# A change to a kernel

A Trainium2 kernel in raw Bass. Each change is traced through the code before it is run; then its result is given, and at the end why.

## The inputs

From the reference program:

~~~python
kernel_name = 'mk_adj_preln_d2_adj_r2_777e24'
~~~

The reference program's inputs, by name, type and shape:

~~~text
x: float32 [128, 128, 512]
adj: float32 [128, 128]
L0_gnn_W_lang: float32 [512, 512]
L0_gnn_W_grav: float32 [512, 512]
L0_gnn_W_V: float32 [512, 512]
L0_gnn_W_O: float32 [512, 512]
L0_gnn_gate_logit: float32 []
L0_gnn_log_sigma: float32 []
L1_gnn_bias: float32 [512]
~~~

## The kernel

This version passes the check below. Parts that the changes do not touch are left out, as marked.

~~~python
from contextlib import ExitStack
import concourse.bass as bass
from concourse import mybir
ALU = mybir.AluOpType
ACT = mybir.ActivationFunctionType
AX = mybir.AxisListType
F32 = mybir.dt.float32
F32R = mybir.dt.float32r
P = 128
GB = 4
SLOTS = 3
BANKS = 4
EPS_LN = 1e-5
EPS = 1e-8
def gnn_pair(nc, x, adj, w_lang, w_grav, w_v, w_o, gate_logit, log_sigma, bias, out):
    B, N, D = x.shape
    assert N == P and B % GB == 0 and D % P == 0 and D <= 512 and D // P == GB
    C = D // P
    NG = B // GB
    TRI = [(a, c) for a in range(C) for c in range(a + 1)]
    SUM, DIFF, SQ, DIFF4, VAR_IN, NEG_MEAN, VAR_BETWEEN, VAR, RSTD, SHIFT = range(10)
    LN_STEPS = 10
    LAST_STEPS = 7
    RN_STEPS = 2
    blk = {ac: n for n, ac in enumerate(TRI)}
    G_USES = 2 * C
    SETUP = C
    PER = G_USES + GB + 2 * GB + GB
    def first_use(i):
        return SETUP + GB + PER * i
    HI_PER = G_USES + 2 * GB
    def first_hi(i):
        return SETUP + GB + HI_PER * i + (C if not isinstance(i, int) or i else 0)
    x_g = x.rearrange("(g b) n d -> g n b d", b=GB)
    out_g = out.rearrange("(g b) n d -> g b n d", b=GB)
    with ExitStack() as ctx:
        def sb(name, shape, dt=F32):
            return ctx.enter_context(nc.sbuf_tensor(name, shape, dt))
        def sem(name):
            return ctx.enter_context(nc.semaphore(name))
        x_ring = sb("x_ring", [P, SLOTS, GB, D])
        h = sb("h", [P, GB, D])
        hT = [sb(f"hT_{s}", [P, C, GB, P], F32R) for s in ("hi", "lo")]
        y = [sb(f"y_{s}", [P, C, GB, 2, P], F32R) for s in ("hi", "lo")]
        Lw = [sb(f"Lw_{s}", [P, 2, len(TRI), P], F32R) for s in ("hi", "lo")]
        MT = [sb(f"MT_{s}", [P, C, D], F32R) for s in ("hi", "lo")]
        v = [sb(f"v_{s}", [P, GB, D], F32R) for s in ("hi", "lo")]
        chain = sb("chain", [P, 3, GB, 2, P])
        P_sb, diag, A = (chain[:, n] for n in range(3))
        K = sb("K", [P, GB, P])
        KT = [sb(f"KT_{s}", [P, GB, P], F32R) for s in ("hi", "lo")]
        x2 = sb("x2", [P, GB, D])
        x_out = sb("x_out", [P, GB, D])
        h2f = sb("h2f", [P, GB, D])
        h2 = [sb(f"h2_{s}", [P, GB, D], F32R) for s in ("hi", "lo")]
# ... lines 56 to 61 left out
        A2 = [sb(f"A2_{s}", [P, P], F32R) for s in ("hi", "lo")]
# ... lines 63 to 73 left out
        sqc = sb("sqc", [P, GB])
        rn = sb("rn", [P, 2, GB])
        rn_lg = rn[:, :, :].rearrange("p l b -> p b l")
        rn_cols = sb("rn_cols", [P, P, GB])
        wr = sb("wr", [P, GB, 2])
        deg = sb("deg", [P, 4, GB, 2])
        raw_l = x2[:, :, :]
        raw_g = h2f[:, :, :]
        raw_v = x_ring[:, SLOTS - 1]
        raw_o = chain[:, 0:2].rearrange("p a b l m -> p (a b l m)").rearrange("p (c n) -> p c n", c=C)
        y_rows = [w[:, :, :, :, :].rearrange("p c b l m -> p (c b l m)").rearrange("p (q n) -> p q n", n=D)
                  for w in y]
        wl_parts = [w[:, 0:C] for w in y_rows]
# ... lines 87 to 89 left out
        rn_dram = nc.dram_tensor("rn_dram", [P, GB], F32).ap()
        ring = ctx.enter_context(nc.psum_tensor("ring", [P, BANKS, 512], F32))
        p_ps = ctx.enter_context(nc.psum_tensor("p_ps", [P, GB, 2, P], F32))
        r_ps = ctx.enter_context(nc.psum_tensor("r_ps", [P, GB, P], F32))
        kt_ps = ctx.enter_context(nc.psum_tensor("kt_ps", [P, GB, P], F32))
        def bank(use):
            return ring[:, use % BANKS]
        side = [p_ps[:, 0:2].rearrange("p b l m -> p (b l m)"), p_ps[:, 2:4].rearrange("p b l m -> p (b l m)"),
# ... lines 98 to 106 left out
        drained = sem("drained")
        hi_ready = sem("hi_ready")
        setup_mm = sem("setup_mm")
        t_done, g_done, p_done, v_done = sem("t_done"), sem("g_done"), sem("p_done"), sem("v_done")
        pt_done, r_done, kt_done, kv_done, l1_done = (
            sem("pt_done"), sem("r_done"), sem("kt_done"), sem("kv_done"), sem("l1_done"))
        h_ready = sem("h_ready")
# ... lines 114 to 123 left out
        deg_step = sem("deg_step")
        k_ready = sem("k_ready")
        kt_split = sem("kt_split")
        h2_split = sem("h2_split")
        ln1_step, ln2_step = sem("ln1_step"), sem("ln2_step")
        h2_split_dve = sem("h2_split_dve")
        ln2_last = sem("ln2_last")
        ln2_rstd = sem("ln2_rstd")
        h2_done = sem("h2_done")
        x2b_ready = sem("x2b_ready")
        diag_ready = sem("diag_ready")
        rn_step = sem("rn_step")
        def passes(hi_lo_lhs, hi_lo_rhs):
            return [(hi_lo_lhs[0], hi_lo_rhs[0]), (hi_lo_lhs[0], hi_lo_rhs[1]), (hi_lo_lhs[1], hi_lo_rhs[0])]
        def wait_for(eng, sem, count):
            if not isinstance(count, int) or count > 0:
                eng.wait_ge(sem, count)
        block = ctx.enter_context(nc.Block())
        @block.sync
        def _(sp):
            def load_x(g):
                sp.dma_start(x_ring[:, bass.ds(g % SLOTS, 1)].rearrange("p s b d -> p (s b) d"),
                             x_g[bass.ds(g, 1)].rearrange("g n b d -> (g n) b d")).then_inc(x_loaded, 16)
            def store_out(g, use):
                for b in range(GB):
                    sp.wait_ge(drained, use + b + 1)
                    sp.dma_start(out_g[bass.ds(g, 1), b].rearrange("g n d -> (g n) d"),
                                 x_out[:, b]).then_inc(out_stored, 16)
            def spread_norms(g):
                sp.wait_ge(rn_step, RN_STEPS * g + 1)
                sp.dma_start(rn_dram, rn[:, 0]).then_inc(rn_stored, 16)
                sp.wait_ge(rn_stored, 16 * g + 16)
                sp.dma_start(rn_cols[:, :, :], rn_dram.unsqueeze(0).to_broadcast([P, P, GB])).then_inc(rn_spread, 16)
            def iteration(i, load=True, store=True, after=True):
                if load:
                    sp.wait_ge(x_loaded, 16 * i + 32)
                    if store:
                        sp.wait_ge(drained, first_use(i) + G_USES + GB)
                    else:
                        sp.wait_ge(w_split, 3 * C)
                    load_x(i + 2)
                if after:
                    spread_norms(i)
                if store:
                    store_out(i - 1, first_use(i) + PER - GB * (1 if after else 2))
            w_rows = w_lang.rearrange("(c p) n -> p c n", p=P)
            for c in range(C):
                sp.dma_start(raw_l[:, c], w_rows[:, c]).then_inc(w_loaded[f"l{c}"], 16)
            sp.dma_start(raw_g, w_grav.rearrange("(c p) n -> p c n", p=P)).then_inc(w_loaded["g"], 16)
            load_x(0)
            sp.dma_start(raw_o, w_o.rearrange("(c p) n -> p c n", p=P)).then_inc(w_loaded["o"], 16)
            sp.dma_start(raw_v, w_v.rearrange("(c p) n -> p c n", p=P)).then_inc(w_loaded["v"], 16)
            sp.wait_ge(x_loaded, 16)
            load_x(1)
            iteration(0, store=False)
            iteration(1)
            with sp.Fori(2, NG - 2) as i:
                iteration(i)
            iteration(NG - 2, load=False)
            iteration(NG - 1, load=False, after=False)
            store_out(NG - 1, first_use(NG))
            sp.wait_ge(out_stored, 16 * GB * NG)
        @block.gpsimd
        def _(pool):
            pool.memset(ident[:, :], 0.0).then_inc(ident_set, 1)
            pool.memset(diag_of[:, :, :], 0.0).then_inc(ident_set, 1)
            pool.memset(off_diag[:, :], 1.0).then_inc(ident_set, 1)
# ... lines 191 to 197 left out
            def std_factors(g, bn, bn_done, t, step):
                pool.wait_ge(bn_done, GB * (g + 1))
                pool.tensor_tensor(t[:, SUM], bn[:, :, 1], bn[:, :, 4], ALU.add).then_inc(step, 1)
                pool.tensor_tensor(t[:, DIFF], bn[:, :, 1], bn[:, :, 4], ALU.subtract).then_inc(step, 1)
                pool.tensor_tensor(t[:, SQ], bn[:, :, 2], bn[:, :, 5], ALU.add).then_inc(step, 1)
                pool.wait_ge(step, LN_STEPS * g + 3)
                pool.tensor_tensor(t[:, DIFF4], t[:, DIFF], quarter[:, :], ALU.mult).then_inc(step, 1)
                pool.tensor_scalar(t[:, VAR_IN], t[:, SQ], 1.0 / D, EPS_LN, ALU.mult, ALU.add).then_inc(step, 1)
                pool.tensor_scalar(t[:, NEG_MEAN], t[:, SUM], -0.5, None, ALU.mult).then_inc(step, 1)
                pool.wait_ge(step, LN_STEPS * g + 4)
                pool.tensor_tensor(t[:, VAR_BETWEEN], t[:, DIFF4], t[:, DIFF], ALU.mult).then_inc(step, 1)
                pool.wait_ge(step, LN_STEPS * g + 7)
                pool.tensor_tensor(t[:, VAR], t[:, VAR_BETWEEN], t[:, VAR_IN], ALU.add).then_inc(step, 1)
                pool.wait_ge(step, LN_STEPS * g + 8)
                pool.tensor_tensor(t[:, RSTD], t[:, VAR], neg_half[:, :], ALU.pow).then_inc(step, 1)
                pool.wait_ge(step, LN_STEPS * g + 9)
                pool.tensor_tensor(t[:, SHIFT], t[:, NEG_MEAN], t[:, RSTD], ALU.mult).then_inc(step, 1)
            def norm1(g):
                wait_for(pool, h_ready, GB * g)
                std_factors(g, bn1, bn1_done, ln1, ln1_step)
            def add_bias(g, b):
                if b == 0:
                    wait_for(pool, out_stored, 16 * GB * g)
                pool.wait_ge(bn2_done, GB * g + b + 1)
                pool.tensor_tensor(x_out[:, b], x2[:, b], bias_sb[:, :], ALU.add).then_inc(x2b_ready, 1)
            def norm2(g):
                std_factors(g, bn2, bn2_done, ln2, ln2_step)
            def h2_lo(g, b):
                pool.wait_ge(h2_hi, GB * g + b + 1)
                pool.tensor_tensor(h2[1][:, b], h2f[:, b], h2[0][:, b].bitcast(F32), ALU.subtract)\
                    .then_inc(h2_split, 1)
            def diagonal(g):
                pool.wait_ge(p_copied, 2 * g + 2)
                wait_for(pool, sq_ready, 2 * g)
                select = diag_of[:, :, :].rearrange("p l m -> p (l m)").unsqueeze(1).to_broadcast([P, GB, 2 * P])
                pool.tensor_tensor(diag.rearrange("p b l m -> p b (l m)"),
                                   P_sb.rearrange("p b l m -> p b (l m)"), select, ALU.mult).then_inc(diag_ready, 1)
            def row_norms(g, steps):
                pool.wait_ge(sq_ready, 2 * g + steps)
                wait_for(pool, k_ready, g)
                pool.tensor_tensor(rn[:, 0], sqc[:, :], neg_half[:, :], ALU.pow).then_inc(rn_step, 1)
                pool.wait_ge(rn_step, RN_STEPS * g + 1)
                pool.tensor_tensor(wr[:, :, :], rn_lg, w8[:, :, :], ALU.mult).then_inc(rn_step, 1)
            def iteration(i, before=True, after=True):
                if after:
                    norm1(i + 1)
                if before:
                    for b in range(GB // 2):
                        add_bias(i - 1, b)
                    norm2(i - 1)
                if after:
                    diagonal(i)
                else:
                    row_norms(i, 3)
                if before:
                    for b in range(GB // 2, GB):
                        add_bias(i - 1, b)
                if after:
                    row_norms(i, 2)
                if before:
                    for b in range(GB):
                        h2_lo(i - 1, b)
# ... lines 260 to 268 left out
            def last_factors(q):
                b0, b1 = q * GB // 2, (q + 1) * GB // 2
                pool.wait_ge(ln2_last, LAST_STEPS * (q + 1))
                pool.tensor_tensor(ln2[:, RSTD, b0:b1], ln2[:, VAR, b0:b1], neg_half[:, b0:b1], ALU.pow)\
                    .then_inc(ln2_rstd, 1)
                pool.wait_ge(ln2_rstd, 2 * q + 1)
                pool.tensor_tensor(ln2[:, SHIFT, b0:b1], ln2[:, NEG_MEAN, b0:b1], ln2[:, RSTD, b0:b1], ALU.mult)\
                    .then_inc(ln2_rstd, 1)
# ... lines 277 to 282 left out
        @block.scalar
        def _(act):
            act.dma_start(gate, gate_logit.unsqueeze(0).to_broadcast([P, 1])).then_inc(consts_loaded, 16)
            act.dma_start(lsig, log_sigma.unsqueeze(0).to_broadcast([P, 1])).then_inc(consts_loaded, 16)
            act.dma_start(adj_sb[:, :], adj).then_inc(consts_loaded, 16)
            act.dma_start(bias_sb[:, :], bias.unsqueeze(0).to_broadcast([P, D])).then_inc(consts_loaded, 16)
            def apply_norm1(g, wait_free=True):
                act.wait_ge(ln1_step, LN_STEPS * (g + 1))
                if wait_free:
                    act.wait_ge(t_done, GB * g)
                for b in range(GB):
                    xb = x_ring[:, bass.ds(g % SLOTS, 1), b].rearrange("p s d -> p (s d)")
                    act.activation(h[:, b], xb, ACT.Relu, bias=ln1[:, SHIFT, b:b + 1],
                                   scale=ln1[:, RSTD, b:b + 1]).then_inc(h_ready, 1)
            def t_hi(g, b, n):
                act.wait_ge(t_done, GB * g + b + 1)
                act.activation(hT[0][:, :, b], bank(n).rearrange("p (c m) -> p c m", c=C), ACT.Copy)\
                   .then_inc(hi_ready, 1)
            def iteration(i, before=True, after=True):
                n = 0
                if before:
                    act.wait_ge(p_done, GB * i)
                for a in range(C):
                    for l in range(2):
                        act.wait_ge(g_done, G_USES * i + n + 1)
                        act.activation(y[0][:, a, :, l], bank(n).rearrange("p (b m) -> p b m", b=GB), ACT.Copy)\
                           .then_inc(hi_ready, 1)
                        n += 1
                        if not before and G_USES - C <= n < G_USES:
                            factor_hi(2 * (n - G_USES + C))
                            factor_hi(2 * (n - G_USES + C) + 1)
                        if before and n == 4:
                            w_g_K_g(i - 1)
                        if before and n == G_USES - 1:
                            kt_copy(i - 1)
                for c in range(C):
                    if not before:
                        act.wait_ge(setup_mm, 3 * C + c + 1)
                        act.activation(MT[0][:, c], bank(n), ACT.Copy).then_inc(hi_ready, 1)
                    n += 1
                if after:
                    apply_norm1(i + 1)
                if before:
                    act.wait_ge(s_ready, i)
                    act.wait_ge(diag_ready, i)
                for half in range(2):
                    act.wait_ge(p_done, GB * i + 2 * half + 2)
                    act.activation(P_sb[:, 2 * half:2 * half + 2], p_ps[:, 2 * half:2 * half + 2], ACT.Copy)\
                       .then_inc(p_copied, 1)
                if not after:
                    shift(i, 2)
                if before:
                    h2_full(i - 1, 0)
                    h2_full(i - 1, 1)
                    act.wait_ge(kv_done, GB * i)
                for b in range(GB):
                    if not after and b == 1:
                        exponentials(i)
                    act.wait_ge(v_done, GB * i + b + 1)
                    act.activation(v[0][:, b], bank(n), ACT.Copy).then_inc(hi_ready, 1)
                    n += 1
                    if after:
                        t_hi(i + 1, b, n)
                        n += 1
                    if not after and b == GB - 2:
                        w_g_K_g(i)
                    if before and b < 3:
                        for q in range(2 * b, 2 * b + 2):
                            (h2_full if b == 0 else h2_copy)(i - 1, q + 2 if b == 0 else q - 2)
                    if b == 0 and after:
                        shift(i, 1)
                if after:
                    exponentials(i)
            def h2_full(g, b, last=False):
                if last:
                    act.wait_ge(ln2_rstd, 2 * (1 + b // (GB // 2)))
                elif b == 0:
                    act.wait_ge(ln2_step, LN_STEPS * (g + 1))
                if b == 0:
                    wait_for(act, h2_split, GB * g)
                act.activation(h2f[:, b], x2[:, b], ACT.Relu, bias=ln2[:, SHIFT, b:b + 1],
                               scale=ln2[:, RSTD, b:b + 1]).then_inc(h2_done, 1)
            def h2_copy(g, b):
                act.wait_ge(h2_done, GB * g + b + 1)
                if b == 0:
                    wait_for(act, l1_done, GB * g)
                act.activation(h2[0][:, b], h2f[:, b], ACT.Copy).then_inc(h2_hi, 1)
            def shift(g, parts):
                act.wait_ge(sq_ready, 2 * g + parts)
                for b in range(GB):
                    e = act.activation(P_sb[:, b, 1], P_sb[:, b, 1], ACT.Identity, bias=sq[:, b, 1:2])
                e.then_inc(p_shifted, 1)
            def exponentials(g):
                act.wait_ge(s_ready, g + 1)
                act.activation(A[:, :, 1], A[:, :, 1], ACT.Exp, scale=inv_sig2).then_inc(exp_done, 1)
            def w_g_K_g(g):
                act.wait_ge(deg_step, 5 * g + 5)
                wait_for(act, kt_done, g)
                for b in range(GB):
                    e = act.activation(K[:, b], A[:, b, 1], ACT.Copy, scale=deg[:, 3, b, 1:2])
                e.then_inc(tg_ready, 1)
            def kt_copy(g):
                act.wait_ge(kt_done, g + 1)
                wait_for(act, kv_done, GB * g)
                act.activation(KT[0][:, :, :], kt_ps[:, :, :], ACT.Copy).then_inc(kt_hi, 1)
            def weight_hi(parts, raw, c, loaded):
                act.wait_ge(loaded, 16)
                act.activation(parts[0][:, c], raw[:, c], ACT.Copy).then_inc(w_hi, 1)
            def factor_hi(q):
                if q < C:
                    weight_hi(wv_parts, raw_v, q, w_loaded["v"])
                else:
                    act.wait_ge(setup_mm, 2 * C + q - C + 1)
                    act.activation(woT_parts[0][:, q - C], side[q - C], ACT.Copy).then_inc(side_hi, 1)
            def lw_hi(l, banks, done):
                for c in range(C):
                    act.wait_ge(setup_mm, C * l + c + 1)
                    for a in range(c, C):
                        e = act.activation(Lw[0][:, l, blk[a, c]], banks[c][:, (a - c) * P:(a - c + 1) * P],
                                           ACT.Copy, scale=0.5 if a == c else 1.0)
                    e.then_inc(done, 1)
            for c in range(C):
                weight_hi(wl_parts, raw_l, c, w_loaded[f"l{c}"])
            for c in range(C):
                weight_hi(wg_parts, raw_g, c, w_loaded["g"])
            lw_hi(0, [bank(c) for c in range(C)], hi_ready)
            act.wait_ge(consts_loaded, 16 * 4)
            act.activation(egate, gate, ACT.Exp, scale=-1.0).then_inc(exp_gate, 1)
            act.activation(sig, lsig, ACT.Exp).then_inc(exp_gate, 1)
            apply_norm1(0, wait_free=False)
            lw_hi(1, side, side_hi)
            for b in range(GB):
                t_hi(0, b, SETUP + b)
            act.wait_ge(a2_step, 1)
            act.activation(A2[0][:, :], adj2[:, :], ACT.Copy).then_inc(a2_hi, 1)
            iteration(0, before=False)
            iteration(1)
            with act.Fori(2, NG - 1) as i:
                iteration(i)
# ... lines 422 to 427 left out
        def _(dve):
            def part(t):
                return t.bitcast(F32)
            def lo(out, ps, hi, n_hi):
                dve.wait_ge(hi_ready, n_hi)
                return dve.tensor_tensor(out, ps, part(hi), ALU.subtract)
            def t_lo(b, n, n_hi):
                return lo(hT[1][:, :, b], bank(n).rearrange("p (c m) -> p c m", c=C), hT[0][:, :, b], n_hi)
            def x_stats(g, b0, b1):
                if b0 == 0:
                    dve.wait_ge(x_loaded, 16 * g + 16)
                    wait_for(dve, ln1_step, LN_STEPS * g)
                for b in range(b0, b1):
                    xb = x_ring[:, bass.ds(g % SLOTS, 1), b].rearrange("p s d -> p (s d)")
                    dve.bn_stats(bn1[:, b], xb).then_inc(bn1_done, 1)
            def similarities(g, last=False):
                if last:
                    dve.wait_ge(r_done, 1)
                else:
                    dve.wait_ge(rn_spread, 16 * g + 16)
                dve.wait_ge(s_ready, g + 1)
                by_col = r_ps[:, :, :] if last else rn_cols[:, :, :].rearrange("p m b -> p b m")
                dve.tensor_tensor(A[:, :, 0], A[:, :, 0], by_col, ALU.mult).then_inc(a_ready, 1)
            maskb = mask[:, :].unsqueeze(1).to_broadcast([P, GB, P])
            def mask_l(g):
                dve.wait_ge(a_ready, 3 * g + 1)
                dve.scalar_tensor_tensor(out=A[:, :, 0], in0=A[:, :, 0], scalar=0.0, in1=maskb,
                                         op0=ALU.max, op1=ALU.mult).then_inc(a_ready, 1)
            def mask_g(g):
                dve.wait_ge(exp_done, g + 1)
                dve.scalar_tensor_tensor(out=A[:, :, 1], in0=A[:, :, 1], scalar=1.0, in1=maskb,
                                         op0=ALU.min, op1=ALU.mult).then_inc(a_ready, 1)
            def row_factors(g):
                dve.wait_ge(a_ready, 3 * g + 3)
                dve.tensor_reduce(deg[:, 0], A, AX.X, ALU.add).then_inc(deg_step, 1)
                dve.wait_ge(deg_step, 5 * g + 1)
                dve.tensor_tensor(deg[:, 1], deg[:, 0], rn_lg, ALU.mult).then_inc(deg_step, 1)
                dve.wait_ge(deg_step, 5 * g + 2)
                dve.tensor_scalar(deg[:, 1], deg[:, 1], EPS, None, ALU.max).then_inc(deg_step, 1)
                dve.wait_ge(deg_step, 5 * g + 3)
                dve.reciprocal(deg[:, 2], deg[:, 1]).then_inc(deg_step, 1)
                dve.wait_ge(deg_step, 5 * g + 4)
                dve.wait_ge(rn_step, RN_STEPS * (g + 1))
                dve.tensor_tensor(deg[:, 3], deg[:, 2], wr[:, :, :], ALU.mult).then_inc(deg_step, 1)
            def combine(g):
                dve.wait_ge(tg_ready, g + 1)
                for b in range(GB):
                    e = dve.scalar_tensor_tensor(out=K[:, b], in0=A[:, b, 0], scalar=deg[:, 3, b, 0:1],
                                                 in1=K[:, b], op0=ALU.mult, op1=ALU.add)
                e.then_inc(k_ready, 1)
            def kt_lo(g):
                dve.wait_ge(kt_hi, g + 1)
                dve.tensor_tensor(KT[1][:, :, :], kt_ps[:, :, :], part(KT[0][:, :, :]), ALU.subtract).then_inc(kt_split, 1)
            def residual(g, n, use, last=False):
                wait_for(dve, h2_done, GB * g)
                wait_for(dve, x2b_ready, GB * g)
                def add(b):
                    xb = x_ring[:, bass.ds(g % SLOTS, 1), b].rearrange("p s d -> p (s d)")
                    dve.wait_ge(kv_done, GB * g + b + 1)
                    dve.tensor_tensor(x2[:, b], bank(n + b), xb, ALU.add).then_inc(drained, 1)
                def stats(b):
                    dve.wait_ge(drained, use + b + 1)
                    dve.bn_stats(bn2[:, b], x2[:, b]).then_inc(bn2_done, 1)
                if last:
                    for b in range(GB):
                        add(b)
                        stats(b)
                        if b % 2 == 1:
                            last_factors(b - 1, b + 1, b // 2 * LAST_STEPS)
                    return
                add(0)
                for b in range(1, GB):
                    add(b)
                    stats(b - 1)
                stats(GB - 1)
            def last_factors(b0, b1, before):
                t = [ln2[:, n, b0:b1] for n in range(LN_STEPS)]
                m0, m1, q0, q1 = (bn2[:, b0:b1, n] for n in (1, 4, 2, 5))
                dve.wait_ge(ln2_step, LN_STEPS * (NG - 1))
                dve.wait_ge(h2_done, GB * (NG - 1))
                dve.wait_ge(bn2_done, GB * (NG - 1) + b1)
                dve.tensor_tensor(t[SUM], m0, m1, ALU.add).then_inc(ln2_last, 1)
                dve.tensor_tensor(t[DIFF], m0, m1, ALU.subtract).then_inc(ln2_last, 1)
                dve.tensor_tensor(t[SQ], q0, q1, ALU.add).then_inc(ln2_last, 1)
                dve.wait_ge(ln2_last, before + 2)
# ... lines 513 to 520 left out
            def h2_lo(g, b):
                dve.wait_ge(h2_hi, GB * g + b + 1)
                dve.tensor_tensor(h2[1][:, b], h2f[:, b], part(h2[0][:, b]), ALU.subtract).then_inc(h2_split_dve, 1)
            def output(g, b, n):
                dve.wait_ge(l1_done, GB * g + b + 1)
                dve.wait_ge(x2b_ready, GB * g + b + 1)
                dve.tensor_tensor(x_out[:, b], bank(n), x_out[:, b], ALU.add).then_inc(drained, 1)
            def iteration(i, before=True, after=True):
                n = 0
                hi = first_hi(i)
                for a in range(C):
                    for l in range(2):
                        hi = hi + 1
                        lo(y[1][:, a, :, l], bank(n).rearrange("p (b m) -> p b m", b=GB), y[0][:, a, :, l], hi)\
                            .then_inc(drained, 1)
                        n += 1
                        if not before and G_USES - C <= n < G_USES:
                            factor_lo(2 * (n - G_USES + C))
                            factor_lo(2 * (n - G_USES + C) + 1)
                        if before and n == 1:
                            mask_g(i - 1)
                        if before and n == 2:
                            row_factors(i - 1)
                        if before and n == 4:
                            combine(i - 1)
                        if n == G_USES - 2:
                            if before and after:
                                x_stats(i + 1, 0, GB // 2)
                            if before:
                                kt_lo(i - 1)
                            if before and after:
                                x_stats(i + 1, GB // 2, GB)
                        if not before and n == G_USES:
                            x_stats(i + 1, 0, GB)
                if before:
                    residual(i - 1, n, first_use(i) + n)
                else:
                    for c in range(C):
                        hi += 1
                        lo(MT[1][:, c], bank(n + c), MT[0][:, c], hi).then_inc(drained, 1)
                n += GB
                if not after:
                    last_chain(i, n, hi)
                    return
                for b in range(GB):
                    hi = hi + 1
                    lo(v[1][:, b], bank(n), v[0][:, b], hi).then_inc(drained, 1)
                    n += 1
                    hi = hi + 1
                    t_lo(b, n, hi).then_inc(drained, 1 if before or b < GB - 1 else 1 + GB)
                    n += 1
                    if b == 0:
                        dve.wait_ge(diag_ready, i + 1)
                        wait_for(dve, rn_step, RN_STEPS * i)
                        wait_for(dve, p_shifted, i)
                        dve.tensor_reduce(sq[:, :, :], diag, AX.X, ALU.add).then_inc(sq_ready, 1)
                        dve.wait_ge(sq_ready, 2 * i + 1)
                        dve.tensor_scalar(sqc[:, :], sq[:, :, 0], EPS * EPS, None, ALU.max).then_inc(sq_ready, 1)
                    if b == 2:
                        sum_s(i)
                if before:
                    for b in range(GB - 1):
                        output(i - 1, b, n + b)
                similarities(i)
                if before:
                    output(i - 1, GB - 1, n + GB - 1)
                mask_l(i)
            def sum_s(g):
                dve.wait_ge(pt_done, g + 1)
                dve.tensor_tensor(A, p_ps[:, :, :, :], P_sb, ALU.add).then_inc(s_ready, 1)
            def last_chain(i, n, hi):
                select = diag_of[:, :, :].rearrange("p l m -> p (l m)").unsqueeze(1).to_broadcast([P, GB // 2, 2 * P])
                dve.wait_ge(rn_step, RN_STEPS * i)
# ... lines 594 to 604 left out
                def v_lo(b):
                    lo(v[1][:, b], bank(n + b), v[0][:, b], hi + b + 1).then_inc(drained, 1)
                v_lo(0)
                sum_s(i)
# ... lines 609 to 620 left out
            def weight_lo(parts, raw, c, n):
                dve.wait_ge(w_hi, n)
                dve.tensor_tensor(parts[1][:, c], raw[:, c], part(parts[0][:, c]), ALU.subtract).then_inc(w_split, 1)
            def factor_lo(q):
                if q < C:
                    weight_lo(wv_parts, raw_v, q, 2 * C + q + 1)
                else:
                    dve.wait_ge(side_hi, q + 1)
                    dve.tensor_tensor(woT_parts[1][:, q - C], side[q - C], part(woT_parts[0][:, q - C]),
                                      ALU.subtract).then_inc(side_split, 1)
            def lw_lo(l, banks, hi_done, done):
                for c in range(C):
                    dve.wait_ge(hi_done, c + 1)
                    for a in range(c, C):
                        e = dve.scalar_tensor_tensor(
                            out=Lw[1][:, l, blk[a, c]], in0=banks[c][:, (a - c) * P:(a - c + 1) * P],
                            scalar=0.5 if a == c else 1.0, in1=part(Lw[0][:, l, blk[a, c]]),
                            op0=ALU.mult, op1=ALU.subtract)
                    e.then_inc(done, 1)
# ... lines 640 to 659 left out
                dve.tensor_copy(w8[:, b], scal[:, 2:4]).then_inc(scalars, 1)
            lw_lo(1, side, side_hi, side_split)
            for b in range(GB):
                t_lo(b, SETUP + b, SETUP + b + 1).then_inc(drained, 1)
            dve.wait_ge(a2_hi, 1)
            dve.tensor_tensor(A2[1][:, :], adj2[:, :], part(A2[0][:, :]), ALU.subtract).then_inc(a2_step, 1)
            iteration(0, before=False)
            iteration(1)
            with dve.Fori(2, NG - 1) as i:
                iteration(i)
            iteration(NG - 1, after=False)
            g = NG - 1
            residual(g, 0, first_use(g) + PER - GB, last=True)
            h2_lo(g, 0)
            for b in range(1, GB):
                h2_lo(g, b)
                output(g, b - 1, b - 1)
            output(g, GB - 1, GB - 1)
        @block.tensor
        def _(pe):
            def free(use):
                wait_for(pe, drained, use - BANKS + 1)
            def transposes_h(g, b, n, use):
                pe.wait_ge(h_ready, GB * g + b + 1)
                free(use)
                for c in range(C):
                    mm = pe.transpose(bank(n)[:, c * P:(c + 1) * P], h[:, b, c * P:(c + 1) * P], ident[:, :])
                mm.then_inc(t_done, 1)
            def product(out, terms):
                for k, (lhsT, rhs) in enumerate(terms):
                    mm = pe.matmul(out, lhsT, rhs, start=(k == 0), stop=(k == len(terms) - 1))
                return mm
            def y_block(a, l, n, use):
                free(use)
                product(bank(n), [t for c in range(a + 1) for t in passes(
                    [w[:, l, blk[a, c]] for w in Lw],
                    [w[:, c].rearrange("p b m -> p (b m)") for w in hT])]).then_inc(g_done, 1)
            def transposes_K(g):
                pe.wait_ge(k_ready, g + 1)
                for b in range(GB):
                    mm = pe.transpose(kt_ps[:, b], K[:, b], ident[:, :])
                mm.then_inc(kt_done, 1)
            def k_v(g, b, n, use):
                free(use)
                product(bank(n), passes([w[:, b] for w in KT], [w[:, b] for w in v])).then_inc(kv_done, 1)
            def layer1(g, b, n, use, last=False):
                if last:
                    pe.wait_ge(h2_split_dve, b + 1)
                else:
                    pe.wait_ge(h2_split, GB * g + b + 1)
                free(use)
                product(bank(n), passes([w[:, :] for w in A2], [w[:, b] for w in h2])).then_inc(l1_done, 1)
            def transposes_rn(g):
                pe.wait_ge(rn_step, RN_STEPS * (g + 1))
                for b in range(GB):
                    mm = pe.transpose(r_ps[:, b], rn[:, 0, b:b + 1].to_broadcast([P, P]), ident[:, :])
                mm.then_inc(r_done, 1)
            def iteration(i, before=True, after=True):
                n, use = 0, first_use(i)
                for a in range(C):
                    for l in range(2):
                        y_block(a, l, n, use + n)
                        n += 1
                        if before and n == G_USES - 1:
                            transposes_K(i - 1)
                        if not before and n == 1:
                            pe.wait_ge(side_split, C)
                if before:
                    pe.wait_ge(kt_split, i)
                    for b in range(GB):
                        k_v(i - 1, b, n + b, use + n + b)
                else:
                    pe.wait_ge(w_split, 3 * C)
                    pe.wait_ge(side_split, 2 * C)
                    for c in range(C):
                        free(use + n + c)
                        product(bank(n + c), [t for e in range(C) for t in passes(
                            [w[:, e, c * P:(c + 1) * P] for w in wv_parts], [w[:, e] for w in woT_parts])])\
                            .then_inc(setup_mm, 1)
                n += GB
                pe.wait_ge(drained, use + G_USES)
                for b in range(GB):
                    product(p_ps[:, b].rearrange("p l m -> p (l m)"), [t for a in range(C) for t in passes(
                        [w[:, a, b] for w in hT],
                        [w[:, a, b].rearrange("p l m -> p (l m)") for w in y])]).then_inc(p_done, 1)
                if not before:
                    pe.wait_ge(drained, use + G_USES + C)
                for b in range(GB):
                    free(use + n)
                    product(bank(n), [t for c in range(C) for t in passes(
                        [w[:, c, b] for w in hT], [w[:, c] for w in MT])]).then_inc(v_done, 1)
                    n += 1
                    if b == (2 if after else 0):
                        pe.wait_ge(p_shifted, i + 1)
                        for k in range(2 * GB):
                            mm = pe.transpose(p_ps[:, k // 2, k % 2], P_sb[:, k // 2, k % 2], ident[:, :])
                        mm.then_inc(pt_done, 1)
                        if not after:
                            transposes_rn(i)
                    if after:
                        transposes_h(i + 1, b, n, use + n)
                        n += 1
                if before:
                    for b in range(GB):
                        if not after and b == GB // 2:
                            transposes_K(i)
                        layer1(i - 1, b, n + b, use + n + b)
            rows = [bank(c) for c in range(C)], side
            for l, parts in enumerate((wl_parts, wg_parts)):
                for e in range(C):
                    pe.wait_ge(w_split, C * l + e + 1)
                    for c in range(C):
                        for k, (lhsT, rhs) in enumerate(passes([w[:, e, c * P:(c + 1) * P] for w in parts],
                                                               [w[:, e, c * P:D] for w in parts])):
                            mm = pe.matmul(rows[l][c][:, 0:D - c * P], lhsT, rhs,
                                           start=(e == 0 and k == 0), stop=(e == C - 1 and k == 2))
                        if e == C - 1:
                            mm.then_inc(setup_mm, 1)
            pe.wait_ge(ident_ready, 4)
            for b in range(GB):
                transposes_h(0, b, SETUP + b, SETUP + b)
            pe.wait_ge(w_loaded["o"], 16)
            for c in range(C):
                pe.wait_ge(side_split, c + 1)
                for q in range(C):
                    mm = pe.transpose(side[c][:, q * P:(q + 1) * P], raw_o[:, q, c * P:(c + 1) * P], ident[:, :])
                mm.then_inc(setup_mm, 1)
            pe.wait_ge(drained, SETUP + GB)
            iteration(0, before=False)
            pe.wait_ge(a2_step, 2)
            iteration(1)
            with pe.Fori(2, NG - 1) as i:
                iteration(i)
            iteration(NG - 1, after=False)
            g = NG - 1
            use = first_use(g) + PER - GB
            pe.wait_ge(kt_split, NG)
            for b in range(GB):
                k_v(g, b, b, use + b)
            for b in range(GB):
                layer1(g, b, b, use + GB + b, last=True)
_INS = ["x", "adj", "L0_gnn_W_lang", "L0_gnn_W_grav", "L0_gnn_W_V", "L0_gnn_W_O",
        "L0_gnn_gate_logit", "L0_gnn_log_sigma", "L1_gnn_bias"]
def kernel(**inputs):
# ... lines 804 to 808 left out
    for name in _INS:
# ... lines 810 to 813 left out
        args.append(nc.dram_tensor(f"in_{name}", a.shape, mybir.dt.from_np(a.dtype), kind="ExternalInput").ap())
    out = nc.dram_tensor("out", arrays["in_x"].shape, F32, kind="ExternalOutput").ap()
# ... lines 816 to 819 left out
~~~

## The check

Each version is built for the chip and then run in the instruction-level simulator with its race detector on. The run must end, and the outputs must be finite and agree with the reference within bounds. A version can fail by a data race, a semaphore race, a deadlock, NaN or inf, wrong values, a read of memory that it has not written, or a refusal by the build. The simulator fills memory that was never written with NaN and refuses most reads of bytes that still belong to an earlier tile. The race detector takes semaphore waits and drains, with what follows from them, as order. Queue order serves between TensorE's matmuls and transposes, except in the row-tile case below; on another engine it does not order a compute instruction's write after an earlier compute instruction's read, whatever the distance. It also counts as data races, when nothing orders them, two engines on one PSUM bank and 32-partition quadrant, reads included; two matmuls from different row tiles of one tiling mode into one bank and quadrant; and two Pool instructions in which different Q7 cores both read or both write the same 16 partitions, the cores being counted from each operand's start partition. A wait on an engine's compute instruction covers its earlier compute instructions. Most reads of SBUF or PSUM bytes last written under another tensor's name are refused, padding included.

## Change 1, to the kernel above

~~~diff
--- before.py
+++ after.py
@@ -7,6 +7,7 @@
 F32 = mybir.dt.float32
 F32R = mybir.dt.float32r
 P = 128
+Q = 32
 GB = 4
 SLOTS = 3
 BANKS = 4
@@ -23,12 +24,15 @@
     LAST_STEPS = 7
     RN_STEPS = 2
     blk = {ac: n for n, ac in enumerate(TRI)}
+    NQ = P // Q
+    TURN = 16 * NQ * NQ
+    assert C == NQ
     G_USES = 2 * C
     SETUP = C
-    PER = G_USES + GB + 2 * GB + GB
+    PER = G_USES + GB + GB + GB
     def first_use(i):
         return SETUP + GB + PER * i
-    HI_PER = G_USES + 2 * GB
+    HI_PER = G_USES + GB
     def first_hi(i):
         return SETUP + GB + HI_PER * i + (C if not isinstance(i, int) or i else 0)
     x_g = x.rearrange("(g b) n d -> g n b d", b=GB)
@@ -77,6 +81,8 @@
         rn_cols = sb("rn_cols", [P, P, GB])
         wr = sb("wr", [P, GB, 2])
         deg = sb("deg", [P, 4, GB, 2])
+        h_turned = sb("h_turned", [P, NQ, C * GB * Q])
+        h_blocks = h2f[:, :, :].rearrange("p b d -> p (b d)").rearrange("p (j e) -> p j e", j=NQ)
         raw_l = x2[:, :, :]
         raw_g = h2f[:, :, :]
         raw_v = x_ring[:, SLOTS - 1]
@@ -127,6 +133,8 @@
         h2_split = sem("h2_split")
         ln1_step, ln2_step = sem("ln1_step"), sem("ln2_step")
         h2_split_dve = sem("h2_split_dve")
+        blocks_ready, turned = sem("blocks_ready"), sem("turned")
+        ht_hi, ht_lo = sem("ht_hi"), sem("ht_lo")
         ln2_last = sem("ln2_last")
         ln2_rstd = sem("ln2_rstd")
         h2_done = sem("h2_done")
@@ -138,6 +146,10 @@
         def wait_for(eng, sem, count):
             if not isinstance(count, int) or count > 0:
                 eng.wait_ge(sem, count)
+        def h_columns(b):
+            return h_turned[:, :, :].rearrange("p i (c b q) -> p c b i q", c=C, b=GB)[:, :, b]
+        def hT_columns(part, b):
+            return hT[part][:, :, b].rearrange("p c (i q) -> p c i q", q=Q)
         block = ctx.enter_context(nc.Block())
         @block.sync
         def _(sp):
@@ -154,7 +166,15 @@
                 sp.dma_start(rn_dram, rn[:, 0]).then_inc(rn_stored, 16)
                 sp.wait_ge(rn_stored, 16 * g + 16)
                 sp.dma_start(rn_cols[:, :, :], rn_dram.unsqueeze(0).to_broadcast([P, P, GB])).then_inc(rn_spread, 16)
+            def turn_h(g):
+                sp.wait_ge(blocks_ready, GB * g)
+                for i in range(NQ):
+                    for j in range(NQ):
+                        sp.dma_start(h_turned[j * Q:(j + 1) * Q, i], h_blocks[i * Q:(i + 1) * Q, j])\
+                          .then_inc(turned, 16)
             def iteration(i, load=True, store=True, after=True):
+                if after:
+                    turn_h(i + 1)
                 if load:
                     sp.wait_ge(x_loaded, 16 * i + 32)
                     if store:
@@ -165,7 +185,7 @@
                 if after:
                     spread_norms(i)
                 if store:
-                    store_out(i - 1, first_use(i) + PER - GB * (1 if after else 2))
+                    store_out(i - 1, first_use(i) + PER - GB)
             w_rows = w_lang.rearrange("(c p) n -> p c n", p=P)
             for c in range(C):
                 sp.dma_start(raw_l[:, c], w_rows[:, c]).then_inc(w_loaded[f"l{c}"], 16)
@@ -286,18 +306,26 @@
             act.dma_start(lsig, log_sigma.unsqueeze(0).to_broadcast([P, 1])).then_inc(consts_loaded, 16)
             act.dma_start(adj_sb[:, :], adj).then_inc(consts_loaded, 16)
             act.dma_start(bias_sb[:, :], bias.unsqueeze(0).to_broadcast([P, D])).then_inc(consts_loaded, 16)
-            def apply_norm1(g, wait_free=True):
-                act.wait_ge(ln1_step, LN_STEPS * (g + 1))
-                if wait_free:
-                    act.wait_ge(t_done, GB * g)
-                for b in range(GB):
+            def normalize(g, b0):
+                if b0 == 0:
+                    act.wait_ge(ln1_step, LN_STEPS * (g + 1))
+                    if isinstance(g, int) and g == 1:
+                        act.wait_ge(t_done, GB)
+                    elif not isinstance(g, int) or g > 1:
+                        act.wait_ge(blocks_ready, GB * (g - 1))
+                for b in range(b0, b0 + GB // 2):
                     xb = x_ring[:, bass.ds(g % SLOTS, 1), b].rearrange("p s d -> p (s d)")
                     act.activation(h[:, b], xb, ACT.Relu, bias=ln1[:, SHIFT, b:b + 1],
                                    scale=ln1[:, RSTD, b:b + 1]).then_inc(h_ready, 1)
-            def t_hi(g, b, n):
-                act.wait_ge(t_done, GB * g + b + 1)
+            def t_hi(b, n):
+                act.wait_ge(t_done, b + 1)
                 act.activation(hT[0][:, :, b], bank(n).rearrange("p (c m) -> p c m", c=C), ACT.Copy)\
                    .then_inc(hi_ready, 1)
+            def turned_hi(g, b):
+                if b == 0:
+                    act.wait_ge(turned, TURN * g)
+                act.wait_ge(v_done, GB * (g - 1) + b + 1)
+                act.activation(hT_columns(0, b), h_columns(b), ACT.Copy).then_inc(ht_hi, 1)
             def iteration(i, before=True, after=True):
                 n = 0
                 if before:
@@ -315,13 +343,13 @@
                             w_g_K_g(i - 1)
                         if before and n == G_USES - 1:
                             kt_copy(i - 1)
+                        if after and G_USES - 2 <= n < G_USES:
+                            normalize(i + 1, (n - G_USES + 2) * GB // 2)
                 for c in range(C):
                     if not before:
                         act.wait_ge(setup_mm, 3 * C + c + 1)
                         act.activation(MT[0][:, c], bank(n), ACT.Copy).then_inc(hi_ready, 1)
                     n += 1
-                if after:
-                    apply_norm1(i + 1)
                 if before:
                     act.wait_ge(s_ready, i)
                     act.wait_ge(diag_ready, i)
@@ -342,8 +370,7 @@
                     act.activation(v[0][:, b], bank(n), ACT.Copy).then_inc(hi_ready, 1)
                     n += 1
                     if after:
-                        t_hi(i + 1, b, n)
-                        n += 1
+                        turned_hi(i + 1, b)
                     if not after and b == GB - 2:
                         w_g_K_g(i)
                     if before and b < 3:
@@ -360,6 +387,7 @@
                     act.wait_ge(ln2_step, LN_STEPS * (g + 1))
                 if b == 0:
                     wait_for(act, h2_split, GB * g)
+                    act.wait_ge(turned, TURN * (min(g + 2, NG - 1) if isinstance(g, int) else g + 2))
                 act.activation(h2f[:, b], x2[:, b], ACT.Relu, bias=ln2[:, SHIFT, b:b + 1],
                                scale=ln2[:, RSTD, b:b + 1]).then_inc(h2_done, 1)
             def h2_copy(g, b):
@@ -409,10 +437,11 @@
             act.wait_ge(consts_loaded, 16 * 4)
             act.activation(egate, gate, ACT.Exp, scale=-1.0).then_inc(exp_gate, 1)
             act.activation(sig, lsig, ACT.Exp).then_inc(exp_gate, 1)
-            apply_norm1(0, wait_free=False)
+            normalize(0, 0)
+            normalize(0, GB // 2)
             lw_hi(1, side, side_hi)
             for b in range(GB):
-                t_hi(0, b, SETUP + b)
+                t_hi(b, SETUP + b)
             act.wait_ge(a2_step, 1)
             act.activation(A2[0][:, :], adj2[:, :], ACT.Copy).then_inc(a2_hi, 1)
             iteration(0, before=False)
@@ -440,6 +469,16 @@
                 for b in range(b0, b1):
                     xb = x_ring[:, bass.ds(g % SLOTS, 1), b].rearrange("p s d -> p (s d)")
                     dve.bn_stats(bn1[:, b], xb).then_inc(bn1_done, 1)
+            def turn_blocks(g, b):
+                if b == 0 and not (isinstance(g, int) and g < 3):
+                    dve.wait_ge(h2_split, GB * (g - 2))
+                dve.wait_ge(h_ready, GB * g + b + 1)
+                out = h_blocks.rearrange("p j (c b q) -> p c b j q", c=C, b=GB)[:, :, b]
+                dve.transpose(out, h[:, b].rearrange("p (c j q) -> p c j q", c=C, j=NQ)).then_inc(blocks_ready, 1)
+            def turned_lo(g, b):
+                dve.wait_ge(ht_hi, GB * (g - 1) + b + 1)
+                dve.tensor_tensor(hT_columns(1, b), h_columns(b), part(hT_columns(0, b)), ALU.subtract)\
+                   .then_inc(ht_lo, 1)
             def similarities(g, last=False):
                 if last:
                     dve.wait_ge(r_done, 1)
@@ -525,7 +564,7 @@
                 dve.wait_ge(l1_done, GB * g + b + 1)
                 dve.wait_ge(x2b_ready, GB * g + b + 1)
                 dve.tensor_tensor(x_out[:, b], bank(n), x_out[:, b], ALU.add).then_inc(drained, 1)
-            def iteration(i, before=True, after=True):
+            def iteration(i, before=True, after=True, stats=True):
                 n = 0
                 hi = first_hi(i)
                 for a in range(C):
@@ -543,15 +582,12 @@
                             row_factors(i - 1)
                         if before and n == 4:
                             combine(i - 1)
-                        if n == G_USES - 2:
-                            if before and after:
-                                x_stats(i + 1, 0, GB // 2)
-                            if before:
-                                kt_lo(i - 1)
-                            if before and after:
-                                x_stats(i + 1, GB // 2, GB)
-                        if not before and n == G_USES:
-                            x_stats(i + 1, 0, GB)
+                        if after and n >= G_USES - 1:
+                            turn_blocks(i + 1, 2 * (n - G_USES + 1))
+                        if before and n == G_USES - 1:
+                            kt_lo(i - 1)
+                        if after and n >= G_USES - 1:
+                            turn_blocks(i + 1, 2 * (n - G_USES + 1) + 1)
                 if before:
                     residual(i - 1, n, first_use(i) + n)
                 else:
@@ -564,11 +600,10 @@
                     return
                 for b in range(GB):
                     hi = hi + 1
-                    lo(v[1][:, b], bank(n), v[0][:, b], hi).then_inc(drained, 1)
+                    lo(v[1][:, b], bank(n), v[0][:, b], hi)\
+                        .then_inc(drained, 1 if before or b < GB - 1 else 1 + GB)
                     n += 1
-                    hi = hi + 1
-                    t_lo(b, n, hi).then_inc(drained, 1 if before or b < GB - 1 else 1 + GB)
-                    n += 1
+                    turned_lo(i + 1, b)
                     if b == 0:
                         dve.wait_ge(diag_ready, i + 1)
                         wait_for(dve, rn_step, RN_STEPS * i)
@@ -578,6 +613,8 @@
                         dve.tensor_scalar(sqc[:, :], sq[:, :, 0], EPS * EPS, None, ALU.max).then_inc(sq_ready, 1)
                     if b == 2:
                         sum_s(i)
+                    if stats and b >= 2:
+                        x_stats(i + 2, (b - 2) * GB // 2, (b - 1) * GB // 2)
                 if before:
                     for b in range(GB - 1):
                         output(i - 1, b, n + b)
@@ -663,10 +700,12 @@
                 t_lo(b, SETUP + b, SETUP + b + 1).then_inc(drained, 1)
             dve.wait_ge(a2_hi, 1)
             dve.tensor_tensor(A2[1][:, :], adj2[:, :], part(A2[0][:, :]), ALU.subtract).then_inc(a2_step, 1)
+            x_stats(1, 0, GB)
             iteration(0, before=False)
             iteration(1)
-            with dve.Fori(2, NG - 1) as i:
+            with dve.Fori(2, NG - 2) as i:
                 iteration(i)
+            iteration(NG - 2, stats=False)
             iteration(NG - 1, after=False)
             g = NG - 1
             residual(g, 0, first_use(g) + PER - GB, last=True)
@@ -679,8 +718,8 @@
         def _(pe):
             def free(use):
                 wait_for(pe, drained, use - BANKS + 1)
-            def transposes_h(g, b, n, use):
-                pe.wait_ge(h_ready, GB * g + b + 1)
+            def transposes_h(b, n, use):
+                pe.wait_ge(h_ready, b + 1)
                 free(use)
                 for c in range(C):
                     mm = pe.transpose(bank(n)[:, c * P:(c + 1) * P], h[:, b, c * P:(c + 1) * P], ident[:, :])
@@ -716,6 +755,7 @@
                 mm.then_inc(r_done, 1)
             def iteration(i, before=True, after=True):
                 n, use = 0, first_use(i)
+                wait_for(pe, ht_lo, GB * i)
                 for a in range(C):
                     for l in range(2):
                         y_block(a, l, n, use + n)
@@ -756,9 +796,6 @@
                         mm.then_inc(pt_done, 1)
                         if not after:
                             transposes_rn(i)
-                    if after:
-                        transposes_h(i + 1, b, n, use + n)
-                        n += 1
                 if before:
                     for b in range(GB):
                         if not after and b == GB // 2:
@@ -777,7 +814,7 @@
                             mm.then_inc(setup_mm, 1)
             pe.wait_ge(ident_ready, 4)
             for b in range(GB):
-                transposes_h(0, b, SETUP + b, SETUP + b)
+                transposes_h(b, SETUP + b, SETUP + b)
             pe.wait_ge(w_loaded["o"], 16)
             for c in range(C):
                 pe.wait_ge(side_split, c + 1)
~~~

### Trace

1. The diff in order.
 - Constants: `Q`, `NQ`=4, `TURN`=256. `PER` goes from 8+4+8+4=24 to 20, and `HI_PER` from 16 to 12.
 - Buffers: `h_turned` (SBUF, 4·512 fp32 = 8192 B per partition); `h_blocks`, a view of `h2f`; semaphores `blocks_ready`, `turned`, `ht_hi`, `ht_lo`; views `h_columns`, `hT_columns`.
 - SP: `turn_h`, 16 DMAs per group; `store_out` inside `iteration` always uses `PER - GB`.
 - ACT: `normalize` replaces `apply_norm1` and moves to n=6 and 7; `turned_hi` replaces the in-loop `t_hi`; `h2_full` gains a wait on `turned`.
 - DVE: `turn_blocks`, `turned_lo`; `x_stats` moves one iteration earlier; `kt_lo` moves to n=7; `iteration(NG - 2, stats=False)` is peeled.
 - PE: in-loop `transposes_h` removed; `wait_for(pe, ht_lo, GB * i)` added.

2. Is the two-stage transpose the right permutation? The DVE transposes 32×32 blocks, so partition i·32+q' of `h_blocks`, at (j, c, b, p'), holds h[node i·32+p', feature c·128+j·32+q']. The DMA moves partitions i·32.. column j to partitions j·32.. column i. `hT_columns` then puts node i·32+p' at feature row j·32+q'. That is hT. All 16 blocks are written, so `h_turned` is filled under its own name before the first read.

3. Operands. The transpose is SBUF to SBUF in fp32 with free dims c, j, q and both block sides 32. The Trainium skill gives the DVE path as 32×32 blocks into SBUF. It does not say how many free dims the builder accepts. The DMA is [32,512] to [32,512], with partitions in dim 0.

4. Space. Printed large buffers: 24576+8192+16384+32768+20480+16384+16384+12288+2048+4096+8192+8192+8192+16384+1024+2048 = 197632 B, and with `h_turned` 205824 B. Against about 208 KiB, about 7,000 B remain for the constants and small tiles, several of them in lines 56 to 61 and 63 to 73, which are left out. The total cannot be formed.

5. Can two `turned` batches mix? The wait `TURN * g` needs batches 1..g. Batch g+1 needs `blocks_ready` GB·(g+1), which needs `normalize(g+1)`, queued on ACT after `turned_hi(g,0)` has waited `TURN * g`. Batches therefore never overlap, and `h2_full(i-1)` waiting TURN·(i+1) stands before `normalize(i+2)`.

6. Is `h2f` shared safely? Group 1: setup reads of `raw_g` finish before `w_split` 8, which PE awaits before the products; `g_done`, then ACT, then `h_ready` brings this to the DVE. Group 2: ACT waited `turned` 256 in iteration 0 before `normalize(2)`. Group 5, in iteration 4: `h2_split` 12 is groups 0..2, and `h2f` of group 2 was filled in iteration 3. In the other direction, `h2_full(3)` waits `turned` 1280, batch 5. Closed both ways.

7. `h` and `hT`. `normalize(g)` waits `blocks_ready` GB·(g-1), all transposes of the previous group; g=1 waits `t_done` 4. `turned_hi` waits `v_done` GB·i+b+1, the last PE reader of that b. PE then waits `ht_lo` GB·i, which carries `ht_hi`. `h_turned` is overwritten only after `blocks_ready` GB·g, later in the DVE queue than `turned_lo(g-1)`.

8. Does SP stall? `turn_h(i+1)` comes first in SP iteration i and needs only y blocks and `normalize(i+1)`. `load_x(i+2)` follows, waiting residual i-1, and `x_stats(i+2)` comes later in that DVE iteration. Its last trip, i=NG-3, reads group NG-1, the last one SP loads. No cycle.

9. `hi_ready`: setup 8; iteration 0 has 8+4+4=16=`HI_PER`+C; later ones 12. `first_hi` agrees. Banks: 20 is a multiple of 4, so local n still matches the use modulo 4.

10. `drained` in a full iteration: y 8, residual 4, v 4, outputs 4 = 20 = `PER`. Iteration 0: 8+4+4, plus GB extra on the last v, = 20. `store_out(i-1)` at +16 matches the outputs at 17..20.

11. The last iteration and the tail. With f=first_use(NG-1), the last iteration takes y 8, `k_v` 4, v 4, `layer1` 4 = 20 uses; `last_chain` is partly left out, but PE's printed uses run to f+19. The old tail constant `first_use(g) + PER - GB` was f+20 and fitted, because an `after=False` iteration lacked the four `t` uses. It now consumes a full `PER`. Were the tail lines adjusted? `residual(g, 0, first_use(g) + PER - GB, last=True)` is unchanged context and gives f+16. PE's `use = first_use(g) + PER - GB` is untouched and also gives f+16. `store_out(NG - 1, first_use(NG))` gives f+20, formerly f+24. All three are GB too low.

12. Consequences. In `residual(last=True)`, `add(0)` raises `drained` to f+21, but `stats(0)` waits only f+17, met before the add was issued. `dve.bn_stats(bn2[:, b], x2[:, b])` thus reads x2[:, 0] right after the write with no effective wait. The Trainium skill states that the DVE's DRAIN does not make a same-engine read-after-write safe. b=1..3 repeat it: waits of f+18..20 against needs of f+22..24. Is there another wait between them? None between `add(b)` and `stats(b)`.

13. Two further cases. `k_v(g,b)` has `free(use+b)` at f+13+b, while bank b must be drained by `output(NG-2,b)` at f+17+b; whether `kt_split` NG covers that lies in the omitted part of `last_chain`. On SP, `store_out(NG-1)` waits f+21+b, which the residual adds satisfy; the outputs finish at f+25+b. The DMA therefore reads `x_out[:, b]` unordered with the `add_bias` write and the `output` write. The stored rows would also be wrong, but the unordered access is what the detector meets first.

14. Weighing. The steady loop closes. The tail has unordered accesses fixed by arithmetic on every schedule: x2 written then read on the DVE, and `x_out` read by DMA against later writes. `drained` rises only on the DVE, in order, so the low waits on it are not themselves a semaphore race, and waits that are too low cannot hang. A build refusal over space or the transpose operand remains a small possibility. The forecast is a data race.

Verdict before the run: it fails with a data race (chance of passing: 4 in 100).

### Result

The version failed with a data race.

~~~text
PsumBankConflict: PSUM bank conflict (core 0): PE WRITE(ring) and the earlier DVE READ(ring) both use PSUM bank 1, partitions 0-31, and nothing orders them: the earlier instruction is DVE instruction #1701 and engine PE is only synchronized with DVE instructions through #1700.
Prior Instruction I-1786 : DVE TensorTensor wait:S[x2b_ready]>=122 out=[dt.float32@x_out_set+512:[[2048, 128], [1, 512]]] in=[dt.float32@ring_set+512:[[2048, 128], [1, 512]], dt.float32@x_out_set+512:[[2048, 128], [1, 512]]] op=AluOpType.add  update:S[drained]++1
Current Instruction I-2989 :  PE Matmult wait:S[drained]>=642 out=[dt.float32@ring_set+512:[[2048, 128], [1, 512]]] in=[dt.float32r@v_hi_set+512:[[2048, 128], [1, 512]], dt.float32r@KT_hi_set+128:[[512, 128], [1, 128]]] start_tensor_calc=True stop_tensor_calc=False tile_size=(128, 128) tile_position=(0, 0) 
~~~

## Trying a fix

Steps 11 and 13 found this. `x2b_ready` 122 marks `output(30, 1)`, so NG is 32 and f is 628; that output raises `drained` to 646. PE's `k_v(31, 1)` waits for only 642. All three tail bases need GB more.

~~~diff
--- before.py
+++ after.py
@@ -202,5 +202,5 @@
             iteration(NG - 2, load=False)
             iteration(NG - 1, load=False, after=False)
-            store_out(NG - 1, first_use(NG))
+            store_out(NG - 1, first_use(NG) + GB)
             sp.wait_ge(out_stored, 16 * GB * NG)
         @block.gpsimd
@@ -709,5 +709,5 @@
             iteration(NG - 1, after=False)
             g = NG - 1
-            residual(g, 0, first_use(g) + PER - GB, last=True)
+            residual(g, 0, first_use(g) + PER, last=True)
             h2_lo(g, 0)
             for b in range(1, GB):
@@ -830,5 +830,5 @@
             iteration(NG - 1, after=False)
             g = NG - 1
-            use = first_use(g) + PER - GB
+            use = first_use(g) + PER
             pe.wait_ge(kt_split, NG)
             for b in range(GB):
~~~

`k_v` now waits for 645 to 648, the four outputs of group 30; `layer1` waits for 649 to 652, the final residual adds. The statistics wait for the same adds, and the stores for 653 to 656, the final outputs. These waits need no later increment of their own chain, so a hang is unlikely. The steady loop had run clean up to the message; the omitted tail lines could still hide a second fault. Chance of passing: 92 in 100.

The patched version passed the check.

The run confirms that raising the three bases by `GB` clears the message and hides no second fault in the simulator; the patched version was not run on a chip. The patch cures the fault. The new waits name the increments that free each bank or mark each `x2` or `x_out` row as written, so they add no spare order and give up no part of the change. The three hunks passed together; none was tested alone.

## Why change 1 failed

The deciding rule is in the message (one PSUM bank, partitions 0-31, nothing orders the two accesses) and in the Trainium skill's PSUM page, where a TensorE write against a VectorE read of one bank and quadrant raises a hardware error, so a run on the chip can fail too (not run). Before the change the last iteration skipped the four transpose uses, so `PER - GB`, 24-4, matched the 20 it consumed.

The trace in hindsight. The forecast was right. Step 11 decided it: all three tail bases GB too low. The reported pair is the one step 13 left open, `k_v` against `output(NG-2,b)`. The run settles that doubt: `kt_split` does not cover b=1. Step 13 rested there on the omitted part of `last_chain`.

Step 14 lists the x2 and `x_out` pairs and leaves out the ring pair of step 13, at which the detector stopped.

One word of step 8 is false: `turn_h(i+1)` does not need "only" the y blocks and `normalize(i+1)`. From group 3 on, `turn_blocks` also waits for `h2_split`, as step 6 uses. That wait names work of the previous Pool iteration, so it closes no cycle.

The x2 pair of step 12 and the `x_out` pair follow from the code but were not run separately. The patched version has neither: `stats(b)` waits 649+b, and the store waits 653+b, the output's own count.

The run also settles the transpose operand of step 3 and the space of step 4: the kernel built, so the operand is accepted and the buffers fit.

To carry over. When a change alters a per-iteration use count, recount the peeled last iteration and every tail base derived from it, on each engine, since a formula that relied on the old difference may now be too low.
